# Input ring of the two-layer pre-activation convolution deepened from four to eight slots, with the statistics prefetch, pad writes and next-window schedule re-timed to match

A Trainium2 kernel in raw Bass, reviewed for correctness before it was run.

## The reference

~~~python
import numpy as np
import jax
import jax.numpy as jnp
def _softmax(x, axis=-1):
    return jax.nn.softmax(x, axis=axis)
def _gelu(x):
    return jax.nn.gelu(x, approximate=True)
def _silu(x):
    return jax.nn.silu(x)
def _sigmoid(x):
    return jax.nn.sigmoid(x)
def _layernorm(x, axis=-1, eps=1e-5):
    m = jnp.mean(x, axis=axis, keepdims=True)
    v = jnp.var(x, axis=axis, keepdims=True)
    return (x - m) / jnp.sqrt(v + eps)
def _scatter_add(tgt, idx, src, axis=0):
    return tgt.at[idx].add(src)
def _segment_sum(src, seg, n):
    return jax.ops.segment_sum(src, seg, n)
kernel_name = 'mk_conv_preact_d2_conv_nchw8_71512b'
def setup_inputs(seed: int = 0):
    np.random.seed(seed)
    _w = jnp.asarray
    def _rec_inputs():
        import jax
        import jax.numpy as jnp
        _gk = jax.random.key(seed)
        x = -9.629e-05 + 1 * jax.random.normal(jax.random.fold_in(_gk, 1), (8, 8, 1024, 1024), jnp.float32)
        return x
    x = _rec_inputs()
    def _L0_conv_setup():
        import jax, jax.numpy as jnp
        import numpy as np
        import math
        B, C_IN, C_OUT = (32, 8, 8)
        H, W = (1024, 1024)
        KH, KW = (3, 3)
        STRIDE = 1
        PAD = 1
        key = jax.random.key(seed)
        k1, k2, k3 = jax.random.split(key, 3)
        stdv = math.sqrt(1.0 / (C_IN * KH * KW))
        x = jax.random.normal(k1, (B, C_IN, H, W), dtype=jnp.float32)
        weight = jax.random.uniform(k2, (C_OUT, C_IN, KH, KW), dtype=jnp.float32, minval=-stdv, maxval=stdv)
        bias = jax.random.uniform(k3, (C_OUT,), dtype=jnp.float32, minval=-stdv, maxval=stdv)
        return {'input': x, 'weight': weight, 'bias': bias}
    _L0_conv_all = _L0_conv_setup()
    _L0_conv_in = {k: v for k, v in _L0_conv_all.items() if k in ('weight', 'bias', )}
    del _L0_conv_all
    def _L1_conv_setup():
        import jax, jax.numpy as jnp
        import numpy as np
        key = jax.random.key(seed)
        k1, k2, k3 = jax.random.split(key, 3)
        x = jax.random.normal(k1, (16, 8, 1024, 1024), dtype=jnp.float32)
        weight = jax.random.normal(k2, (8, 8, 3, 3), dtype=jnp.float32) * 0.1
        bias = jax.random.normal(k3, (8,), dtype=jnp.float32) * 0.1
        return {'x': x, 'weight': weight, 'bias': bias}
    _L1_conv_all = _L1_conv_setup()
    _L1_conv_in = {k: v for k, v in _L1_conv_all.items() if k in ('weight', 'bias', )}
    del _L1_conv_all
    return {
        "x": x,
        "L0_conv_weight": _L0_conv_in["weight"],
        "L0_conv_bias": _L0_conv_in["bias"],
        "L1_conv_weight": _L1_conv_in["weight"],
        "L1_conv_bias": _L1_conv_in["bias"],
    }
def reference(x, L0_conv_weight, L0_conv_bias, L1_conv_weight, L1_conv_bias):
    import jax
    import jax.numpy as jnp
    def _L0_conv_ref(input, weight, bias):
        import jax, jax.numpy as jnp
        import numpy as np
        import math
        B, C_IN, C_OUT = (32, 8, 8)
        H, W = (1024, 1024)
        KH, KW = (3, 3)
        STRIDE = 1
        PAD = 1
        out = jax.lax.conv_general_dilated(input, weight, window_strides=(STRIDE, STRIDE), padding=[(PAD, PAD), (PAD, PAD)], dimension_numbers=('NCHW', 'OIHW', 'NCHW'))
        return out + bias[None, :, None, None]
    def _L1_conv_ref(x, weight, bias):
        import jax, jax.numpy as jnp
        import numpy as np
        out = jax.lax.conv_general_dilated(x, weight, window_strides=(1, 1), padding=((1, 1), (1, 1)), dimension_numbers=('NCHW', 'OIHW', 'NCHW'))
        return out + bias[None, :, None, None]
    def _gn(v, G=4, eps=1e-5):
        B_, C_, H_, W_ = v.shape
        g = v.reshape(B_, G, C_ // G, H_, W_)
        m = jnp.mean(g, axis=(2, 3, 4), keepdims=True)
        s = jnp.var(g, axis=(2, 3, 4), keepdims=True)
        return ((g - m) / jnp.sqrt(s + eps)).reshape(v.shape)
    def _ln_c(v, eps=1e-6):
        m = jnp.mean(v, axis=1, keepdims=True)
        s = jnp.var(v, axis=1, keepdims=True)
        return (v - m) / jnp.sqrt(s + eps)
    def _ln_t(v, eps=1e-5):
        m = jnp.mean(v, axis=-1, keepdims=True)
        s = jnp.var(v, axis=-1, keepdims=True)
        return (v - m) / jnp.sqrt(s + eps)
    def _to_tokens(v):
        B_, C_, H_, W_ = v.shape
        return v.reshape(B_, C_, H_ * W_).transpose(0, 2, 1)
    def _from_tokens(t, like):
        B_, C_, H_, W_ = like.shape
        return t.transpose(0, 2, 1).reshape(B_, C_, H_, W_)
    x = x + _L0_conv_ref(_gn(x), L0_conv_weight, L0_conv_bias)
    x = x + _L1_conv_ref(_gn(x), L1_conv_weight, L1_conv_bias)
    return x
_drawn_inputs = setup_inputs
def setup_inputs(seed=0):
    import zlib
    import numpy as np
    out = dict(_drawn_inputs(seed))
    spreads = {}
    factors = {}
    for name, (base, spread) in spreads.items():
        noise = np.random.default_rng([zlib.crc32(name.encode()), seed]).standard_normal(out[name].shape)
        drawn = base * np.exp(spread * noise) if base else spread * noise
        out[name] = jnp.asarray(drawn.astype(out[name].dtype))
    for name, factor in factors.items():
        out[name] = (out[name] * factor).astype(out[name].dtype)
    return out
~~~

## The kernel before

This version passed the check below.

Parts that the change does not touch are left out, as marked.

~~~python
from contextlib import ExitStack
import concourse.bass as bass
from concourse import mybir
F32 = mybir.dt.float32
ALU = mybir.AluOpType
ACT = mybir.ActivationFunctionType
AX_X = mybir.AxisListType.X
P = 128
HALF = P // 2
CH = 8
IMAGES = 8
SIDE = 1024
GROUPS = 4
GROUP_CH = CH // GROUPS
GROUP_SIZE = GROUP_CH * SIDE * SIDE
ROWS = P // CH
EPS = 1e-5
BANK = 512
KW = 3
ROWS_IN = 8
ROWS_OUT = 6
BANDS = 2
UNIT_ROWS = BANDS * ROWS_OUT
UNITS = SIDE // UNIT_ROWS
LAST = UNITS
STEPS = UNITS + 1
LAST_ROW = UNITS * UNIT_ROWS
LAST_ROWS = SIDE - LAST_ROW
LAST_MID = LAST_ROWS - 1
LAST_IN = SIDE - ROWS_IN
PAIRS = IMAGES // 2
BOTH = 2 * GROUPS
RING = 4
HEAD = 5
TRIPS = 15
TAIL = HEAD + TRIPS * RING
VALID = 16
OUT_ROWS = BANDS * ROWS_OUT * CH
STAT_ROWS = 256
X_TRIPS = TRIPS + 1
STATS = 2 * CH * SIDE // STAT_ROWS
STAT_SLOTS = 4
STAT_PARTS = STAT_ROWS * SIDE // P // BANK
PER_GROUP = STATS * STAT_PARTS // BOTH
PAIR = 2 * CH
COLS1 = VALID + CH * ROWS_OUT + VALID
INNER, TOP, BOTTOM = range(3)
FIRST, SECOND, LAST_BAND = range(3)
BLOCKS0 = (((8, 0, 1), (16, 1, 2), (32, 5, 2), (48, 3, 2)),
           ((0, 5, 2), (16, 1, 2), (32, 3, 2)),
           ((16, 5, 2), (48, 7, 1)))
PLACES = ((0, 8, 16, 24, 48, 56, 32, 40), (32, 40, 16, 24, 48, 56, 0, 8))
TAKEN_IN = (range(ROWS_IN), range(1, ROWS_IN), range(LAST_ROWS + 1))
MID_PARTS = 80
assert LAST_ROWS == 4 and TAIL <= UNITS - 18
class Window:
    def __init__(self, w, layer, pair, x_pair=None, x_each=0, x_first=0):
        self.w, self.layer, self.pair = w, layer, pair
        self.parity = w % 2
        self.image = 2 * pair
        self.x_pair, self.x_each, self.x_first = x_pair, x_each, x_first
WINDOWS = (Window(0, 0, 0, 1, 4, 0), Window(1, 0, 1, 2, 2, 0), Window(2, 1, 0, 2, 2, STATS // 2),
           Window(3, 0, 2, 3, 2, 0), Window(4, 1, 1, 3, 2, STATS // 2), Window(5, 0, 3),
           Window(6, 1, 2), Window(7, 1, 3))
def same_layer_before(win):
    return sum(v.layer == win.layer for v in WINDOWS[:win.w])
def x_tiles_before(win):
    return STATS + X_TRIPS * sum(v.x_each for v in WINDOWS[:win.w])
def x_uses_before(win, s):
    return STATS // STAT_SLOTS + X_TRIPS * sum(s < v.x_each for v in WINDOWS[:win.w])
def x_slot(win, j):
    if not win.x_each or j % (RING // win.x_each):
        return None
    return j * win.x_each // RING
class Unit:
    def __init__(self, win, b, k=0):
        self.win, self.b, self.k = win, b, k
        self.last = b == LAST
        self.n = k * RING + b
        self.kind = BOTTOM if self.last else TOP if isinstance(self.n, int) and b == 0 else INNER
        self.bank = b % 2
        at = win.w * STEPS + b
        self.slot, self.turn = at % RING, k + at // RING
        self.count = k * RING + at
        self.layer_count = k * RING + (same_layer_before(win) * STEPS + b)
        at = win.w * UNITS + b
        self.out_slot = RING if self.last else at % RING
        self.out_turn = k + at // RING
    def before(self, d):
        at = self.win.w * STEPS + self.b - d
        if at < 0:
            return None
        w, b = divmod(at, STEPS)
        return Unit(WINDOWS[w], b, self.k) if w == self.win.w else Unit(WINDOWS[w], b)
    def after(self, d):
        w, b = divmod(self.win.w * STEPS + self.b + d, STEPS)
        if w == len(WINDOWS):
            return None
        return Unit(WINDOWS[w], b, self.k) if w == self.win.w else Unit(WINDOWS[w], b)
    def out_before(self):
        if self.last:
            return Unit(WINDOWS[self.win.w - 1], LAST) if self.win.w else None
        at = self.win.w * UNITS + self.b - RING
        if at < 0:
            return None
        w, b = divmod(at, UNITS)
        return Unit(WINDOWS[w], b, self.k) if w == self.win.w else Unit(WINDOWS[w], b)
def last_stores(w):
    return sum(2 if v.layer == 0 else LAST_ROWS for v in WINDOWS[:w])
def in_order(engine, win, step):
    for b in range(HEAD):
        step(Unit(win, b), None)
    with engine.Fori(0, TRIPS) as k:
        for j in range(RING):
            step(Unit(win, HEAD + j, k), (j, k))
    for b in range(TAIL, STEPS):
        step(Unit(win, b), None)
def conv_preact_blocks(nc: bass.Bass, x: bass.AP, taps: bass.AP, bias_in: bass.AP,
                       group_sums: bass.AP, out: bass.AP):
    mid = nc.dram_tensor("mid_dram", (IMAGES, SIDE * CH, SIDE), F32).ap()
    x_rows = x.rearrange("n c h w -> (n c h) w")
    with ExitStack() as ctx:
        def sb(name, shape, dt=F32):
            return ctx.enter_context(nc.sbuf_tensor(name, shape, dt))
        def sem(name):
            return ctx.enter_context(nc.semaphore(name))
        x_tile = sb("x_tile", [P, RING, BANDS, SIDE + 2])
        out_tile = sb("out_tile", [P, RING + 1, 2, SIDE])
        stat_tile = sb("stat_tile", [P, STAT_SLOTS, STAT_PARTS * BANK])
        rows0 = sb("rows0", [P, KW + 1, HALF])
        band0 = sb("band0", [P, KW + 1, 3, HALF])
        rows1 = sb("rows1", [P, 3, KW, HALF])
        band1 = sb("band1", [P, 3, KW, COLS1])
        ident1 = sb("ident1", [P, COLS1])
        same_group = sb("same_group", [P, P])
        bias_col = sb("bias_col", [P, 2])
        one = sb("one", [P, HALF])
        own_group = sb("own_group", [P, 2, 2, BOTH])
        mid_group = sb("mid_group", [P, 3, GROUPS])
# ... lines 140 to 144 left out
        unused = sb("unused", [P, BANK])
        pad = sb("pad", [P, 2, BANDS, 2])
        ones = sb("ones", [P, BANDS, 2])
        bn_x = sb("bn_x", [P, STATS * STAT_PARTS, 6])
        bn_mid = sb("bn_mid", [P, 2, 2, STEPS * 2, 6])
        mv_x = sb("mv_x", [P, BOTH, 2])
        mv_mid = sb("mv_mid", [P, 3, 2, 2])
# ... lines 152 to 156 left out
        rstd = sb("rstd", [P, BOTH])
        newton = sb("newton", [P, BOTH])
        picked = sb("picked", [P, 2, 2, BOTH])
        own_mean = sb("own_mean", [P, 2])
        own_rstd = sb("own_rstd", [P, 2])
        taken = sb("taken", [P, 2])
        conv = ctx.enter_context(nc.psum_tensor("conv", [P, 2, 2, SIDE], F32))
        setup_loaded = sem("setup_loaded")
        SETUP = 16 * (3 * ROWS_IN + sum(len(rows) for rows in TAKEN_IN) + 2)
        bands_zeroed = sem("bands_zeroed")
        constants = sem("constants")
        CONSTANTS = 1 + 2 * (1 + ROWS_OUT) + 5 + 4 * 3
        x_loaded = [sem(f"x_loaded{s}") for s in range(RING)]
        stored = [sem(f"stored{s}") for s in range(RING)]
        stored_last = sem("stored_last")
        stat_loaded = [sem(f"stat_loaded{s}") for s in range(STAT_SLOTS)]
        stat_used = sem("stat_used")
        edge_loaded = sem("edge_loaded")
        first_halo, second_halo = sem("first_halo"), sem("second_halo")
        unit_begun, results_seen = sem("unit_begun"), sem("results_seen")
        conv_done = sem("conv_done")
        evicted_a = sem("evicted_a")
        evicted_v = sem("evicted_v")
        mid_taken = sem("mid_taken")
        mean_share, mean_summed, mean_read = sem("mean_share"), sem("mean_summed"), sem("mean_read")
        var_share, var_summed, var_read = sem("var_share"), sem("var_summed"), sem("var_read")
        root_done = sem("root_done")
        pad_known, pads_written = sem("pad_known"), sem("pads_written")
        taken_known, bias_summed = sem("taken_known"), sem("bias_summed")
        wts_ready = sem("wts_ready")
        chain = sem("chain")
        def row_in(unit, band):
            return LAST_IN if unit.last else unit.n * UNIT_ROWS + ROWS_OUT * band
        def halos_through(unit):
            return same_layer_before(unit.win) * UNITS + unit.n
        AGGREGATE, MEAN, VAR, ROOT, WEIGHTS = (TAIL + RING + d for d in (0, 5, 6, 8, 10))
        BIAS = WEIGHTS + 2
        block = ctx.enter_context(nc.Block())
        @block.sync
        def _(sp):
            def load_stat(pair, t, s, used=None):
                if used is not None:
                    sp.wait_ge(stat_used, used)
                sp.dma_start(stat_tile[:, s],
                             x_rows[bass.ds(t * STAT_ROWS + pair * (2 * CH * SIDE), STAT_ROWS), :]
                             .rearrange("(p a) w -> p (a w)", p=P)).then_inc(stat_loaded[s], 16)
            def window(win):
                def step(unit, in_loop):
                    if not in_loop and unit.b == HEAD - 1:
                        for s in range(win.x_each):
                            load_stat(win.x_pair, win.x_first + s, s,
                                      x_tiles_before(win) + s + 1 - win.x_each)
                    if in_loop and x_slot(win, in_loop[0]) is not None:
                        j, k = in_loop
                        s = x_slot(win, j)
                        load_stat(win.x_pair, k * win.x_each + (win.x_first + s + win.x_each), s,
                                  k * win.x_each + (x_tiles_before(win) + s + 1))
                in_order(sp, win, step)
            for s in range(STAT_SLOTS):
                load_stat(0, s, s)
            with sp.Fori(1, STATS // STAT_SLOTS) as k:
                for s in range(STAT_SLOTS):
                    load_stat(0, k * STAT_SLOTS + s, s, k * STAT_SLOTS + (s + 1 - STAT_SLOTS))
            for win in WINDOWS:
                window(win)
            for s in range(RING):
                sp.wait_ge(stored[s], 32 * len(range(s, len(WINDOWS) * UNITS, RING)))
            sp.wait_ge(stored_last, 16 * last_stores(len(WINDOWS)))
        @block.gpsimd
        def _(pool):
# ... lines 227 to 258 left out
            for region, steps, start, end, first, below in (
# ... lines 260 to 264 left out
                alone(pool.tensor_scalar(part, same_group[start:end, 0:CH:GROUP_CH],
                                         float(ROWS * GROUP_CH * P * steps * SIDE / GROUP_SIZE),
                                         0.0, ALU.mult, ALU.add))
                alone(pool.affine_select(part, part, [[0, GROUPS]], ALU.is_ge, 0.0, -first, 1))
                alone(pool.affine_select(part, part, [[0, GROUPS]], ALU.is_ge, 0.0, below - 1, -1))
            def wait_for_result(unit):
                pool.wait_ge(evicted_a, unit.count + 1)
                pool.sem_inc(results_seen)
                if unit.win.layer == 1:
                    pool.wait_ge(evicted_v, unit.layer_count + 1)
                    pool.sem_inc(results_seen)
            def store(unit):
                win, slot = unit.win, unit.out_slot
                if unit.last and win.layer == 0:
                    both = mid[win.image:win.image + 2].rearrange("n r w -> r n w")
                    first = CH + UNITS * OUT_ROWS
                    for at, part, rows in ((0, PAIR, PAIR), (PAIR, 3 * PAIR, CH)):
                        pool.dma_start(both[first + at:first + at + rows],
                                       out_tile[part:part + rows, slot, :]).then_inc(stored_last, 16)
                    return
                if win.layer == 0:
                    extra = CH if isinstance(unit.n, int) and unit.n == 0 else 0
                    for i in range(2):
                        pool.dma_start(mid[win.image + i, bass.ds(unit.n * OUT_ROWS + (CH - extra),
# ... lines 289 to 292 left out
                pair = out[win.image:win.image + 2].rearrange("n c r w -> (n c) r w")
                if unit.last:
                    for r in range(LAST_ROWS):
                        pool.dma_start(pair[:, LAST_ROW + r, :],
                                       out_tile[VALID + r:VALID + OUT_ROWS:ROWS_OUT, slot, 0]) \
                          .then_inc(stored_last, 16)
                    return
                for band in range(BANDS):
                    row = unit.n * UNIT_ROWS + band * ROWS_OUT
                    pool.dma_start(pair[:, bass.ds(row, ROWS_OUT), :],
                                   out_tile[VALID:VALID + OUT_ROWS, slot, band]) \
                        .then_inc(stored[slot], 16)
            pads = [0]
            def write_pads(unit):
                pads[0] += 1
                earlier = unit.before(RING)
                if earlier is not None:
                    pool.wait_ge(conv_done, earlier.count + 1)
                pool.tensor_copy(x_tile[:, unit.slot, :, 0:SIDE + 2:SIDE + 1],
                                 pad[:, unit.win.parity]).then_inc(pads_written, 1)
            def copy_first_halo(unit):
                earlier = unit.before(1)
                pool.wait_ge(x_loaded[earlier.slot], (earlier.turn + 1) * 32)
                pool.sem_inc(results_seen)
                pool.wait_ge(pads_written, pads[0])
                pool.tensor_copy(x_tile[0:PAIR, unit.slot, :, 1:SIDE + 1],
                                 x_tile[HALF:HALF + PAIR, earlier.slot, :, 1:SIDE + 1]) \
                    .then_inc(first_halo, 1)
            pool.wait_ge(pad_known, 1)
            for b in range(RING):
                write_pads(Unit(WINDOWS[0], b))
            for win in WINDOWS:
                def step(unit, in_loop):
                    wait_for_result(unit)
                    store(unit)
                    following = unit.after(RING)
                    if following is not None and following.b < RING and not in_loop \
                            and following.win is not win:
                        if following.b == 0:
                            pool.wait_ge(pad_known, following.win.w + 1)
                        if win.layer == 1:
                            halo = unit if unit.last else unit.after(1)
                            pool.wait_ge(first_halo, halos_through(halo))
                        write_pads(following)
                    following = unit.after(2)
                    if following is not None and following.win.layer == 1 and following.b:
                        copy_first_halo(following)
                in_order(pool, win, step)
        @block.scalar
        def _(act):
            act.dma_start(bias_col[:, :], bias_in).then_inc(setup_loaded, 16)
            act.dma_start(same_group[:, :], group_sums[:, 0, :]).then_inc(setup_loaded, 16)
            act.wait_ge(bands_zeroed, 1)
            for r in range(ROWS_IN):
                lo, hi = max(r - 1, 0), min(r + 2, ROWS_IN)
# ... lines 348 to 357 left out
            def evict(unit):
                win, slot, bank = unit.win, unit.out_slot, unit.bank
                act.wait_ge(conv_done, unit.count + 1)
                earlier = unit.out_before()
                if earlier is not None:
                    if unit.last:
                        act.wait_ge(stored_last, 16 * last_stores(win.w))
                    else:
                        act.wait_ge(stored[slot], unit.out_turn * 32)
                    if earlier.win.layer == 0:
                        act.wait_ge(mid_taken, earlier.layer_count + 1)
                if win.layer == 0:
                    parts = HALF if unit.last else P
                    for i in range(2):
                        last = act.activation(out_tile[0:parts, slot, i], conv[0:parts, bank, i],
                                              ACT.Identity,
                                              bias=bias0[0:parts, win.parity, int(unit.last),
                                                         i:i + 1])
                else:
                    last = act.activation(out_tile[:, slot, 0], conv[:, bank, 0], ACT.Identity,
                                          bias=bias1[:, win.parity, unit.kind:unit.kind + 1])
                last.then_inc(evicted_a, 1)
            def load(unit):
                win, slot = unit.win, unit.slot
                if win.layer == 0 and not unit.last:
                    for band in range(BANDS):
                        rows = x[win.image:win.image + 2, :, bass.ds(row_in(unit, band), ROWS_IN), :]
                        act.dma_start(x_tile[:, slot, band, 1:SIDE + 1],
                                      rows.rearrange("n c r w -> (n c) r w")) \
                            .then_inc(x_loaded[slot], 16)
                    return
                if win.layer == 0:
                    for i in range(2):
                        act.dma_start(x_tile[HALF * i:HALF * (i + 1), slot, 0, 1:SIDE + 1],
                                      x[win.image + i, :, LAST_IN:SIDE, :]) \
                            .then_inc(x_loaded[slot], 16)
                    return
                def load_rows(part, first, rows, done):
                    both = mid[win.image:win.image + 2, bass.ds(first, rows), :]
                    act.dma_start(x_tile[part:part + rows, slot, :, 1:SIDE + 1],
                                  both.rearrange("n r w -> r n w")).then_inc(done, 16)
                first = unit.n * OUT_ROWS + CH
                if unit.last:
                    load_rows(PAIR, first, PAIR, x_loaded[slot])
                    load_rows(3 * PAIR, first + PAIR, CH, x_loaded[slot])
                    return
                if unit.kind == TOP:
                    load_rows(CH, 0, CH, edge_loaded)
                load_rows(VALID, first, MID_PARTS, x_loaded[slot])
                load_rows(P - PAIR, first + MID_PARTS, PAIR, x_loaded[slot])
            def copy_second_halo(unit):
                act.wait_ge(x_loaded[unit.slot], (unit.turn + 1) * 32)
                act.activation(x_tile[HALF + HALF // 2:HALF + HALF // 2 + PAIR, unit.slot, :,
                                      1:SIDE + 1],
                               x_tile[HALF // 2:HALF // 2 + PAIR, unit.slot, :, 1:SIDE + 1],
                               ACT.Identity).then_inc(second_halo, 1)
            def wait_for_mid(win):
                done = next(v.w for v in WINDOWS if v.layer == 0 and v.pair == win.pair) + 1
                for s in range(RING):
                    act.wait_ge(stored[s], 32 * len(range(s, done * UNITS, RING)))
                act.wait_ge(stored_last, 16 * last_stores(done))
            def take_root(n):
                act.wait_ge(var_read, n + 1)
                act.activation(root[:, :], var[:, :], ACT.Sqrt).then_inc(root_done, 1)
            for b in range(RING):
                load(Unit(WINDOWS[0], b))
            take_root(0)
            for win in WINDOWS:
                act.wait_ge(wts_ready, win.w + 1)
                def step(unit, in_loop):
                    if not in_loop and unit.b == ROOT and win.w + 1 < len(WINDOWS):
                        take_root(win.w + 1)
                    evict(unit)
                    following = unit.after(RING)
                    if following is not None:
                        if following.b == 0 and following.win.layer == 1:
                            wait_for_mid(following.win)
                        neighbour = unit.after(1)
                        if win.layer == 1 and neighbour is not None and neighbour.win is win:
                            act.wait_ge(first_halo, halos_through(neighbour))
                        load(following)
                    following = unit.after(2)
                    if following is not None and following.win.layer == 1 and not following.last:
                        copy_second_halo(following)
                in_order(act, win, step)
        @block.tensor
        def _(pe):
            def mean_sum(n, bank):
                pe.wait_ge(mean_share, n + 1)
                regions = 1 if WINDOWS[n].layer == 0 else 3
                for region in range(regions):
                    last = nc.tensor.matmul(conv[:, bank, 1, BANK:BANK + BOTH], average[:, :],
# ... lines 450 to 452 left out
            def var_sum(n, bank):
                pe.wait_ge(var_share, n + 1)
                regions = 1 if WINDOWS[n].layer == 0 else 3
                for region in range(regions):
                    last = nc.tensor.matmul(conv[:, bank, 1, BANK:BANK + BOTH], average[:, :],
# ... lines 458 to 462 left out
            def bias_sum(n, bank):
                pe.wait_ge(taken_known, n + 1)
                if WINDOWS[n].layer == 0:
                    for kind, band, layout in ((0, 0, FIRST), (0, 1, SECOND), (1, 0, LAST_BAND)):
                        for i in range(2):
# ... lines 468 to 470 left out
                            for kw in range(KW):
                                last = nc.tensor.matmul(to, band0[half, kw, layout],
                                                        taken[half, 0:1], start=(kw == 0),
                                                        stop=(kw == KW - 1))
                else:
                    for kind in range(3):
                        for i in range(2):
# ... lines 478 to 484 left out
                last.then_inc(bias_summed, 1)
            def wait_for_bank(earlier):
                pe.wait_ge(evicted_a, earlier.count + 1)
                if earlier.win.layer == 1:
                    pe.wait_ge(evicted_v, earlier.layer_count + 1)
            def convolve(unit, read=None):
                win, slot, bank = unit.win, unit.slot, unit.bank
                pe.wait_ge(x_loaded[slot], (unit.turn + 1) * 32)
                if win.layer == 1:
                    if unit.kind == TOP:
                        pe.wait_ge(edge_loaded, 16 * (same_layer_before(win) + 1))
                    else:
                        pe.wait_ge(first_halo, halos_through(unit))
                    if not unit.last:
                        pe.wait_ge(second_halo, halos_through(unit) + 1)
                if isinstance(unit.n, int) and unit.n < RING:
                    pe.wait_ge(pads_written, win.w * RING + unit.n + 1)
                pe.sem_inc(unit_begun)
                for c in range(0, SIDE, BANK):
                    if c and read is not None:
                        pe.wait_ge(*read)
                    for kw in range(KW):
                        for half in range(1 if unit.last and win.layer else 2):
                            for middle in range(1 if unit.last and not win.layer else 2):
                                if win.layer == 0:
                                    i, band = half, middle
                                    weights = wts0[HALF * i:HALF * (i + 1), win.parity, kw,
                                                   LAST_BAND if unit.last else band]
                                    to = conv[HALF * band:HALF * (band + 1), bank, i, c:c + BANK]
                                else:
                                    band, i = half, middle
                                    weights = wts1[HALF * band:HALF * (band + 1), win.parity, i,
                                                   INNER if band else unit.kind, kw, own(i)]
                                    to = conv[HALF * i:HALF * (i + 1), bank, band, c:c + BANK]
                                last = nc.tensor.matmul(
                                    to, weights,
                                    x_tile[HALF * half:HALF * (half + 1), slot, middle,
                                           c + kw:c + kw + BANK],
                                    start=(kw == 0), stop=(kw == KW - 1))
                last.then_inc(conv_done, 1)
            pe.wait_ge(setup_loaded, SETUP)
            pe.wait_ge(constants, CONSTANTS)
            mean_sum(0, 0)
            var_sum(0, 1)
            bias_sum(0, 0)
            for win in WINDOWS:
                pe.wait_ge(wts_ready, win.w + 1)
                def step(unit, in_loop):
                    earlier = unit.before(2)
                    if earlier is not None:
                        wait_for_bank(earlier)
                    read = None
                    if not in_loop and win.w + 1 < len(WINDOWS):
                        if unit.b == MEAN:
                            mean_sum(win.w + 1, unit.bank)
                            read = mean_read, win.w + 2
                        if unit.b == VAR:
                            var_sum(win.w + 1, unit.bank)
                            read = var_read, win.w + 2
# ... lines 544 to 546 left out
                    convolve(unit, read)
                in_order(pe, win, step)
        @block.vector
        def _(dve):
# ... lines 551 to 554 left out
            def wait_for_all():
                dve.wait_ge(chain, steps[0])
            def take_x(t, s):
                for q in range(STAT_PARTS):
                    last = dve.bn_stats(
# ... lines 560 to 562 left out
            def take_mid(unit):
                parts = HALF if unit.last else P
                dve.wait_ge(evicted_a, unit.count + 1)
                for i in range(2):
                    for h in range(SIDE // BANK):
                        last = dve.bn_stats(
                            bn_mid[0:parts, unit.win.pair % 2, i, bass.ds(unit.n * 2 + h, 1), :]
# ... lines 570 to 572 left out
            def evict(unit):
# ... lines 574 to 576 left out
                win, slot, bank = unit.win, unit.out_slot, unit.bank
                dve.wait_ge(conv_done, unit.count + 1)
                earlier = unit.out_before()
                if earlier is not None:
                    dve.wait_ge(stored[slot], unit.out_turn * 32)
                    if earlier.win.layer == 0:
                        dve.wait_ge(mid_taken, earlier.layer_count + 1)
                dve.tensor_scalar(out_tile[:, slot, 1], conv[:, bank, 1],
                                  bias1[:, win.parity, INNER:INNER + 1], None, ALU.add) \
# ... lines 586 to 590 left out
            def aggregate_mid(of, region, i):
                first, end = ((0, 2 * UNITS), (2 * UNITS, 2 * STEPS), (0, 2))[region]
                return dve.bn_aggr(mv_mid[:, region, i, :],
                                   bn_mid[:, of.pair % 2, i, first:end, :]
                                   .rearrange("p a b -> p (a b)"))
            def mean_shares(n):
                of = WINDOWS[n]
                wait_for_all()
                if of.layer == 0:
# ... lines 600 to 607 left out
            def var_shares(n, bank):
                of = WINDOWS[n]
                dve.wait_ge(mean_summed, n + 1)
                after_all(dve.tensor_copy(mean[:, :], conv[:, bank, 1, BANK:BANK + BOTH]))
# ... lines 612 to 643 left out
            def make_weights(n):
                win = WINDOWS[n]
                layer, parity = win.layer, win.parity
                dve.wait_ge(root_done, n + 1)
# ... lines 648 to 674 left out
                if layer == 0:
# ... lines 676 to 678 left out
                    dve.tensor_tensor(wts0[:, parity, 1], wts0[:, parity, 1], band0[:, KW], ALU.add)
                else:
                    for i in range(2):
                        last = dve.tensor_scalar(wts1[:, parity, i], band1[:, :, :, :],
# ... lines 683 to 689 left out
            def make_bias(n, bank):
                win = WINDOWS[n]
                dve.wait_ge(bias_summed, n + 1)
                if win.layer == 0:
                    for kind, parts in ((0, P), (1, HALF)):
                        for i in range(2):
                            last = dve.tensor_scalar(bias0[0:parts, win.parity, kind, i:i + 1],
                                                     conv[0:parts, bank, i,
                                                          BANK + kind:BANK + kind + 1],
                                                     bias_col[0:parts, 0:1], None, ALU.add)
                else:
                    last = dve.tensor_copy(bias1[:, win.parity], conv[:, bank, 0, BANK:BANK + 3])
                last.then_inc(wts_ready, 1)
# ... lines 703 to 716 left out
            after_all(last)
            with dve.Fori(0, STATS // STAT_SLOTS) as k:
                for s in range(STAT_SLOTS):
                    dve.wait_ge(stat_loaded[s], (k + 1) * 16)
                    take_x(k * STAT_SLOTS + s, s)
            dve.wait_ge(stat_used, STATS)
            for g in range(BOTH):
                last = aggregate_x(g)
# ... lines 725 to 743 left out
            for win in WINDOWS:
                n = win.w + 1
                following = WINDOWS[n] if n < len(WINDOWS) else None
                def prepare(b):
                    if following is None:
                        return
                    at = b - AGGREGATE
                    if 0 <= at < 4:
                        if at == 0:
                            if following.layer == 0:
                                dve.wait_ge(stat_used, x_tiles_before(following))
                            else:
                                dve.wait_ge(mid_taken, (following.pair + 1) * STEPS)
                        if following.layer == 0:
                            for g in range(2 * at, 2 * at + 2):
                                last = aggregate_x(g)
                        elif at < 2:
                            last = aggregate_mid(following, 0, at)
                        else:
                            aggregate_mid(following, at - 1, 0)
                            last = aggregate_mid(following, at - 1, 1)
                        after_all(last)
                        if at == 3:
                            mean_shares(n)
                    if b == MEAN:
                        var_shares(n, b % 2)
                    if b == VAR:
                        variance(n, b % 2)
                    if b == WEIGHTS:
                        make_weights(n)
                    if b == BIAS:
                        make_bias(n, b % 2)
                def step(unit, in_loop):
                    if not in_loop:
                        prepare(unit.b)
                    j, k = in_loop or (unit.b - TAIL, TRIPS)
                    if 0 <= j < RING and x_slot(win, j) is not None:
                        s = x_slot(win, j)
                        dve.wait_ge(stat_loaded[s], (k + (x_uses_before(win, s) + 1)) * 16)
                        take_x(k * win.x_each + (win.x_first + s), s)
                    if win.layer:
                        evict(unit)
                    else:
                        take_mid(unit)
                in_order(dve, win, step)
def _taps(weight, np):
    return np.transpose(np.asarray(weight)[:, :, ::-1, :], (1, 3, 2, 0)).reshape(CH, KW, -1)
def _group_sums(np):
    channel, row = np.arange(P) % CH, np.arange(P) // CH
    same = (channel[:, None] // GROUP_CH) == (channel[None, :] // GROUP_CH)
    inner = (row >= 1) & (row <= ROWS - 2)
    parts = (same / (ROWS * GROUP_CH), same * inner[:, None] / GROUP_SIZE,
# ... lines 796 to 798 left out
def kernel(x, L0_conv_weight, L0_conv_bias, L1_conv_weight, L1_conv_bias):
# ... lines 800 to 803 left out
    arrays = {
# ... lines 805 to 807 left out
        "bias_dram": np.ascontiguousarray(np.tile(biases, (ROWS, 1))),
# ... lines 809 to 811 left out
    args = [nc.dram_tensor(name, a.shape, mybir.dt.from_np(a.dtype), kind="ExternalInput").ap()
            for name, a in arrays.items()]
    out = nc.dram_tensor("out_dram", (IMAGES, CH, SIDE, SIDE), F32, kind="ExternalOutput").ap()
# ... lines 815 to 818 left out
~~~

## The change

The input tile `x_tile` gets eight slots (`X_RING`) instead of four, so ScalarE can issue the load of a unit eight units ahead of its convolution. Output slots stay at four, and the runtime loop body is unrolled to eight units with seven trips. The statistics stream keeps four slots, but each window that prefetches now consumes four or eight tiles per trip and always prefetches four tiles ahead. Pad columns are written for eight units per window: four at the end of the previous window and four at the start of the current one. The steps that prepare the next window's mean, variance, root and weights are packed closer together.

~~~diff
--- before.py
+++ after.py
@@ -30,11 +30,12 @@
 LAST_IN = SIDE - ROWS_IN
 PAIRS = IMAGES // 2
 BOTH = 2 * GROUPS
 RING = 4
-HEAD = 5
-TRIPS = 15
-TAIL = HEAD + TRIPS * RING
+X_RING = 8
+HEAD = X_RING + 1
+TRIPS = 7
+TAIL = HEAD + TRIPS * X_RING
 VALID = 16
 OUT_ROWS = BANDS * ROWS_OUT * CH
 STAT_ROWS = 256
 X_TRIPS = TRIPS + 1
@@ -58,35 +59,33 @@
         self.w, self.layer, self.pair = w, layer, pair
         self.parity = w % 2
         self.image = 2 * pair
         self.x_pair, self.x_each, self.x_first = x_pair, x_each, x_first
-WINDOWS = (Window(0, 0, 0, 1, 4, 0), Window(1, 0, 1, 2, 2, 0), Window(2, 1, 0, 2, 2, STATS // 2),
-           Window(3, 0, 2, 3, 2, 0), Window(4, 1, 1, 3, 2, STATS // 2), Window(5, 0, 3),
+WINDOWS = (Window(0, 0, 0, 1, 8, 0), Window(1, 0, 1, 2, 4, 0), Window(2, 1, 0, 2, 4, STATS // 2),
+           Window(3, 0, 2, 3, 4, 0), Window(4, 1, 1, 3, 4, STATS // 2), Window(5, 0, 3),
            Window(6, 1, 2), Window(7, 1, 3))
 def same_layer_before(win):
     return sum(v.layer == win.layer for v in WINDOWS[:win.w])
 def x_tiles_before(win):
     return STATS + X_TRIPS * sum(v.x_each for v in WINDOWS[:win.w])
-def x_uses_before(win, s):
-    return STATS // STAT_SLOTS + X_TRIPS * sum(s < v.x_each for v in WINDOWS[:win.w])
-def x_slot(win, j):
-    if not win.x_each or j % (RING // win.x_each):
+def x_tile_of(win, j):
+    if not win.x_each or j % (X_RING // win.x_each):
         return None
-    return j * win.x_each // RING
+    return j * win.x_each // X_RING
 class Unit:
     def __init__(self, win, b, k=0):
         self.win, self.b, self.k = win, b, k
         self.last = b == LAST
-        self.n = k * RING + b
+        self.n = k * X_RING + b
         self.kind = BOTTOM if self.last else TOP if isinstance(self.n, int) and b == 0 else INNER
         self.bank = b % 2
         at = win.w * STEPS + b
-        self.slot, self.turn = at % RING, k + at // RING
-        self.count = k * RING + at
-        self.layer_count = k * RING + (same_layer_before(win) * STEPS + b)
+        self.slot, self.turn = at % X_RING, k + at // X_RING
+        self.count = k * X_RING + at
+        self.layer_count = k * X_RING + (same_layer_before(win) * STEPS + b)
         at = win.w * UNITS + b
         self.out_slot = RING if self.last else at % RING
-        self.out_turn = k + at // RING
+        self.out_turn = k * (X_RING // RING) + at // RING
     def before(self, d):
         at = self.win.w * STEPS + self.b - d
         if at < 0:
             return None
@@ -110,9 +109,9 @@
 def in_order(engine, win, step):
     for b in range(HEAD):
         step(Unit(win, b), None)
     with engine.Fori(0, TRIPS) as k:
-        for j in range(RING):
+        for j in range(X_RING):
             step(Unit(win, HEAD + j, k), (j, k))
     for b in range(TAIL, STEPS):
         step(Unit(win, b), None)
 def conv_preact_blocks(nc: bass.Bass, x: bass.AP, taps: bass.AP, bias_in: bass.AP,
@@ -123,9 +122,9 @@
         def sb(name, shape, dt=F32):
             return ctx.enter_context(nc.sbuf_tensor(name, shape, dt))
         def sem(name):
             return ctx.enter_context(nc.semaphore(name))
-        x_tile = sb("x_tile", [P, RING, BANDS, SIDE + 2])
+        x_tile = sb("x_tile", [P, X_RING, BANDS, SIDE + 2])
         out_tile = sb("out_tile", [P, RING + 1, 2, SIDE])
         stat_tile = sb("stat_tile", [P, STAT_SLOTS, STAT_PARTS * BANK])
         rows0 = sb("rows0", [P, KW + 1, HALF])
         band0 = sb("band0", [P, KW + 1, 3, HALF])
@@ -165,9 +164,9 @@
         SETUP = 16 * (3 * ROWS_IN + sum(len(rows) for rows in TAKEN_IN) + 2)
         bands_zeroed = sem("bands_zeroed")
         constants = sem("constants")
         CONSTANTS = 1 + 2 * (1 + ROWS_OUT) + 5 + 4 * 3
-        x_loaded = [sem(f"x_loaded{s}") for s in range(RING)]
+        x_loaded = [sem(f"x_loaded{s}") for s in range(X_RING)]
         stored = [sem(f"stored{s}") for s in range(RING)]
         stored_last = sem("stored_last")
         stat_loaded = [sem(f"stat_loaded{s}") for s in range(STAT_SLOTS)]
         stat_used = sem("stat_used")
@@ -188,9 +187,9 @@
         def row_in(unit, band):
             return LAST_IN if unit.last else unit.n * UNIT_ROWS + ROWS_OUT * band
         def halos_through(unit):
             return same_layer_before(unit.win) * UNITS + unit.n
-        AGGREGATE, MEAN, VAR, ROOT, WEIGHTS = (TAIL + RING + d for d in (0, 5, 6, 8, 10))
+        AGGREGATE, MEAN, VAR, ROOT, WEIGHTS = (TAIL + X_RING + d for d in (0, 4, 5, 6, 7))
         BIAS = WEIGHTS + 2
         block = ctx.enter_context(nc.Block())
         @block.sync
         def _(sp):
@@ -201,17 +200,18 @@
                              x_rows[bass.ds(t * STAT_ROWS + pair * (2 * CH * SIDE), STAT_ROWS), :]
                              .rearrange("(p a) w -> p (a w)", p=P)).then_inc(stat_loaded[s], 16)
             def window(win):
                 def step(unit, in_loop):
-                    if not in_loop and unit.b == HEAD - 1:
-                        for s in range(win.x_each):
-                            load_stat(win.x_pair, win.x_first + s, s,
-                                      x_tiles_before(win) + s + 1 - win.x_each)
-                    if in_loop and x_slot(win, in_loop[0]) is not None:
-                        j, k = in_loop
-                        s = x_slot(win, j)
-                        load_stat(win.x_pair, k * win.x_each + (win.x_first + s + win.x_each), s,
-                                  k * win.x_each + (x_tiles_before(win) + s + 1))
+                    if not in_loop and unit.b == HEAD - 1 and win.x_each:
+                        for i in range(STAT_SLOTS):
+                            load_stat(win.x_pair, win.x_first + i, i,
+                                      x_tiles_before(win) + i + 1 - STAT_SLOTS)
+                    j, k = in_loop or (unit.b - TAIL, TRIPS)
+                    i = x_tile_of(win, j) if 0 <= j < X_RING else None
+                    if i is not None and (in_loop or i + STAT_SLOTS < win.x_each):
+                        load_stat(win.x_pair, k * win.x_each + (win.x_first + i + STAT_SLOTS),
+                                  i % STAT_SLOTS,
+                                  k * win.x_each + (x_tiles_before(win) + i + 1))
                 in_order(sp, win, step)
             for s in range(STAT_SLOTS):
                 load_stat(0, s, s)
             with sp.Fori(1, STATS // STAT_SLOTS) as k:
@@ -301,12 +301,12 @@
                     row = unit.n * UNIT_ROWS + band * ROWS_OUT
                     pool.dma_start(pair[:, bass.ds(row, ROWS_OUT), :],
                                    out_tile[VALID:VALID + OUT_ROWS, slot, band]) \
                         .then_inc(stored[slot], 16)
-            pads = [0]
+            pads, copied = [0], [0]
             def write_pads(unit):
                 pads[0] += 1
-                earlier = unit.before(RING)
+                earlier = unit.before(X_RING)
                 if earlier is not None:
                     pool.wait_ge(conv_done, earlier.count + 1)
                 pool.tensor_copy(x_tile[:, unit.slot, :, 0:SIDE + 2:SIDE + 1],
                                  pad[:, unit.win.parity]).then_inc(pads_written, 1)
@@ -317,23 +317,24 @@
                 pool.wait_ge(pads_written, pads[0])
                 pool.tensor_copy(x_tile[0:PAIR, unit.slot, :, 1:SIDE + 1],
                                  x_tile[HALF:HALF + PAIR, earlier.slot, :, 1:SIDE + 1]) \
                     .then_inc(first_halo, 1)
+                if isinstance(unit.n, int):
+                    copied[0] = halos_through(unit)
             pool.wait_ge(pad_known, 1)
-            for b in range(RING):
+            for b in range(X_RING):
                 write_pads(Unit(WINDOWS[0], b))
             for win in WINDOWS:
                 def step(unit, in_loop):
                     wait_for_result(unit)
                     store(unit)
                     following = unit.after(RING)
-                    if following is not None and following.b < RING and not in_loop \
-                            and following.win is not win:
+                    if following is not None and following.b < X_RING and not in_loop \
+                            and (following.win is not win or win.w):
                         if following.b == 0:
                             pool.wait_ge(pad_known, following.win.w + 1)
-                        if win.layer == 1:
-                            halo = unit if unit.last else unit.after(1)
-                            pool.wait_ge(first_halo, halos_through(halo))
+                        if copied[0]:
+                            pool.wait_ge(first_halo, copied[0])
                         write_pads(following)
                     following = unit.after(2)
                     if following is not None and following.win.layer == 1 and following.b:
                         copy_first_halo(following)
@@ -418,18 +419,18 @@
                 act.wait_ge(stored_last, 16 * last_stores(done))
             def take_root(n):
                 act.wait_ge(var_read, n + 1)
                 act.activation(root[:, :], var[:, :], ACT.Sqrt).then_inc(root_done, 1)
-            for b in range(RING):
+            for b in range(X_RING):
                 load(Unit(WINDOWS[0], b))
             take_root(0)
             for win in WINDOWS:
                 act.wait_ge(wts_ready, win.w + 1)
                 def step(unit, in_loop):
                     if not in_loop and unit.b == ROOT and win.w + 1 < len(WINDOWS):
                         take_root(win.w + 1)
                     evict(unit)
-                    following = unit.after(RING)
+                    following = unit.after(X_RING)
                     if following is not None:
                         if following.b == 0 and following.win.layer == 1:
                             wait_for_mid(following.win)
                         neighbour = unit.after(1)
@@ -496,10 +497,10 @@
                     else:
                         pe.wait_ge(first_halo, halos_through(unit))
                     if not unit.last:
                         pe.wait_ge(second_halo, halos_through(unit) + 1)
-                if isinstance(unit.n, int) and unit.n < RING:
-                    pe.wait_ge(pads_written, win.w * RING + unit.n + 1)
+                if isinstance(unit.n, int) and unit.n < X_RING:
+                    pe.wait_ge(pads_written, win.w * X_RING + unit.n + 1)
                 pe.sem_inc(unit_begun)
                 for c in range(0, SIDE, BANK):
                     if c and read is not None:
                         pe.wait_ge(*read)
@@ -776,12 +777,14 @@
                 def step(unit, in_loop):
                     if not in_loop:
                         prepare(unit.b)
                     j, k = in_loop or (unit.b - TAIL, TRIPS)
-                    if 0 <= j < RING and x_slot(win, j) is not None:
-                        s = x_slot(win, j)
-                        dve.wait_ge(stat_loaded[s], (k + (x_uses_before(win, s) + 1)) * 16)
-                        take_x(k * win.x_each + (win.x_first + s), s)
+                    i = x_tile_of(win, j) if 0 <= j < X_RING else None
+                    if i is not None:
+                        s = i % STAT_SLOTS
+                        turn = (x_tiles_before(win) + i) // STAT_SLOTS + 1
+                        dve.wait_ge(stat_loaded[s], (k * (win.x_each // STAT_SLOTS) + turn) * 16)
+                        take_x(k * win.x_each + (win.x_first + i), s)
                     if win.layer:
                         evict(unit)
                     else:
                         take_mid(unit)
~~~

## The check

The check is the build for the chip, then a run in the instruction-level simulator with its race detector on. The run must end, and the outputs must be finite and agree with the reference within bounds. The ways it can end:

A. it passes
B. a data race: two accesses to the same memory (SBUF, PSUM or DRAM) that nothing orders, a PSUM bank conflict among them
C. a semaphore race: a wait that different increments can meet, or an increment or clear that is not ordered with a wait and can change what the wait sees
D. deadlock or hang: instructions wait on each other for ever, whether the build finds the cycle, the simulator stops, or the run times out
E. NaN or inf turns up in an output or on the way
F. wrong values: finite, but they differ from the reference by more than the check allows
G. a read of memory that was never written or still holds another tile's data, or an access out of bounds
H. the build refuses the kernel: no space, an operand or instruction that the hardware rules do not allow, or a check of the builder such as low-precision accumulation
I. the chip stops the program with an error

## The review, before the run

**Constants.** `HEAD` = 9, `TRIPS` = 7 and `TAIL` = 65, so the assert `TAIL <= UNITS - 18` holds (65 ≤ 67). `x_tile` grows to 8·2·1026·4 = 65,664 bytes per partition. With `out_tile` (40,960), `stat_tile` (32,768), the visible small tiles and an estimate for the hidden ones, the total is about 192,000 bytes. The SBUF page gives about 208 KiB usable.

**Unit arithmetic.** One trip advances eight units, so `at % X_RING` and `at % RING` are both fixed per body position. `turn` is `k + at // 8`, and `out_turn` is `k * 2 + at // 4`. `count` and `layer_count` advance by 8. `before(8)` from the first loop unit gives b = 1. `after(8)` from the last gives n = 72. Neither leaves the window.

**x_tile reload.** ScalarE loads unit b+8 after `evict(unit)` has waited for `conv_done` of b, the slot's previous user. In layer 1 it also waits `first_halo` for b+1, the only other cross-engine reader of that slot. Each slot gets 32 increments per turn, and the next load cannot start before the previous wait was met. `wait_for_mid` moves from step 82 to step 78, but it always names a window that is already finished (1, 2, 4 and 6 windows done).

**Pads.** Window 0 writes eight up front. Later windows write 0–3 at steps 82–85 and 4–7 at their own steps 0–3. The n-th pad of window w is therefore number 8w+n+1, which is exactly PE's wait. `earlier = unit.before(X_RING)` is the slot's last user. `win.w` being 0 stops window 0 from repeating pads 4–7. The eight slots are all covered by `HEAD` units, where `n` is an int.

**Pad and halo order on GpSimd.** `copied[0]` is not updated inside the loop. In a layer 1 window steps 65–81 refresh it before the first pad at step 82, where it names the halo of unit 83, already issued. At window 2 step 0 it is 1, the copy issued at window 1 step 85. It never names a future copy.

**Statistics.** Tile totals are 64, 32, 32, 32 and 32, and `x_tiles_before` runs 64, 128, 160, 192, 224, 256. Tile G+4 is loaded after `stat_used` ≥ G+1, into the same slot. For window 0 the loop loads up to tile 59 and the tail loads 60–63. For `x_each` = 4 the last trip loads 28–31 and the tail loads nothing. The DVE wait is (G // 4 + 1)·16 in every case. The last tile falls at step 72, and `AGGREGATE` is 73.

**Next-window preparation.** This area deserves the least trust, because the gaps shrink to one step: shares at 76, MEAN 77, VAR 78, ROOT 79, WEIGHTS 80, BIAS 82.
- PE at 77 needs `mean_share`, which DVE gives before its own step-76 eviction.
- The second half of convolution 77 needs `mean_read`, from DVE at the start of step 77.
- PE at 78 needs `var_share`, from the same DVE call, and unit 76 evicted.
- ScalarE at 79 needs `var_read`, from DVE at 78.
- DVE at 80 needs `root_done`, which ScalarE gives before evicting 79.
- GpSimd at 82 needs `pad_known`, from DVE at 80.

No edge points back to a later step, so there is no cycle. PE and DVE both derive the bank from b, and the sums sit in the 512-column half that `read` protects, so the first-half matmuls use another PSUM bank.

**Pad source.** `pad[:, parity]` is rewritten at step 80 of the next window. All eight reads of it precede convolution 7 of the current one through `pads_written`.

**Uninitialised reads and numerics.** Window 0 fills both bands of all eight slots before layer 1 reads any stale rows. The arithmetic is unchanged.

The remaining doubts are hidden lines and register use in the doubled loop bodies.

A 82%, B 5%, C 2%, D 4%, E 1%, F 2%, G 1%, H 3%, I 0%

Forecast: A

## The result

The version passed the check. It also gave the right result on a Trainium2 chip.

## An earlier try

An earlier version of this change deadlocked:

~~~text
DeadlockException: Deadlock detected!
simulate(): machine quiescent with 5 timeline(s) still parked — deadlock:
  core 0 I-11395: parked on SemWait { wait: SyncWait { sync_type: semaphore, id: 122, ant_name: Some("first_halo"), wait_mode: sem_ge_imm, wait_value: Some(80), wait_reg: None }, receive_overhead_ns: 12 }
  core 0 I-1718: parked on SemWait { wait: SyncWait { sync_type: semaphore, id: 137, ant_name: Some("pad_known"), wait_mode: sem_ge_imm, wait_value: Some(4), wait_reg: None }, receive_overhead_ns: 8 }
  core 0 I-19580: parked on SemWait { wait: SyncWait { sync_type: semaphore, id: 126, ant_name: Some("conv_done"), wait_mode: sem_ge_imm, wait_value: Some(253), wait_reg: None }, receive_overhead_ns: 11 }
  core 0 I-21698: parked on SemWait { wait: SyncWait { sync_type: semaphore, id: 120, ant_name: Some("stat_used"), wait_mode: sem_ge_reg, wait_value: None, wait_reg: Some("SP_tmp_407") }, receive_overhead_ns: 0 }
  core 0 I-5615: parked on SemWait { wait: SyncWait { sync_type: semaphore, id: 122, ant_name: Some("first_halo"), wait_mode: sem_ge_imm, wait_value: Some(80), wait_reg: None }, receive_overhead_ns: 4 }
  Core 0: PL waits for DVE, DVE waits for PE, PE waits for PL.
[cut]
~~~

From that version to this one:

~~~diff
--- before.py
+++ after.py
@@ -182,19 +182,19 @@
         root_done = sem("root_done")
         pad_known, pads_written = sem("pad_known"), sem("pads_written")
         taken_known, bias_summed = sem("taken_known"), sem("bias_summed")
         wts_ready = sem("wts_ready")
         chain = sem("chain")
         def row_in(unit, band):
             return LAST_IN if unit.last else unit.n * UNIT_ROWS + ROWS_OUT * band
         def halos_through(unit):
             return same_layer_before(unit.win) * UNITS + unit.n
-        AGGREGATE, MEAN, VAR, ROOT, WEIGHTS = (TAIL + X_RING + d for d in (0, 4, 5, 7, 8))
+        AGGREGATE, MEAN, VAR, ROOT, WEIGHTS = (TAIL + X_RING + d for d in (0, 4, 5, 6, 7))
         BIAS = WEIGHTS + 2
         block = ctx.enter_context(nc.Block())
         @block.sync
         def _(sp):
             def load_stat(pair, t, s, used=None):
                 if used is not None:
                     sp.wait_ge(stat_used, used)
                 sp.dma_start(stat_tile[:, s],
                              x_rows[bass.ds(t * STAT_ROWS + pair * (2 * CH * SIDE), STAT_ROWS), :]
@@ -296,49 +296,50 @@
                         pool.dma_start(pair[:, LAST_ROW + r, :],
                                        out_tile[VALID + r:VALID + OUT_ROWS:ROWS_OUT, slot, 0]) \
                           .then_inc(stored_last, 16)
                     return
                 for band in range(BANDS):
                     row = unit.n * UNIT_ROWS + band * ROWS_OUT
                     pool.dma_start(pair[:, bass.ds(row, ROWS_OUT), :],
                                    out_tile[VALID:VALID + OUT_ROWS, slot, band]) \
                         .then_inc(stored[slot], 16)
-            pads = [0]
+            pads, copied = [0], [0]
             def write_pads(unit):
                 pads[0] += 1
                 earlier = unit.before(X_RING)
                 if earlier is not None:
                     pool.wait_ge(conv_done, earlier.count + 1)
                 pool.tensor_copy(x_tile[:, unit.slot, :, 0:SIDE + 2:SIDE + 1],
                                  pad[:, unit.win.parity]).then_inc(pads_written, 1)
             def copy_first_halo(unit):
                 earlier = unit.before(1)
                 pool.wait_ge(x_loaded[earlier.slot], (earlier.turn + 1) * 32)
                 pool.sem_inc(results_seen)
                 pool.wait_ge(pads_written, pads[0])
                 pool.tensor_copy(x_tile[0:PAIR, unit.slot, :, 1:SIDE + 1],
                                  x_tile[HALF:HALF + PAIR, earlier.slot, :, 1:SIDE + 1]) \
                     .then_inc(first_halo, 1)
+                if isinstance(unit.n, int):
+                    copied[0] = halos_through(unit)
             pool.wait_ge(pad_known, 1)
             for b in range(X_RING):
                 write_pads(Unit(WINDOWS[0], b))
             for win in WINDOWS:
                 def step(unit, in_loop):
                     wait_for_result(unit)
                     store(unit)
-                    following = unit.after(X_RING)
+                    following = unit.after(RING)
                     if following is not None and following.b < X_RING and not in_loop \
-                            and following.win is not win:
+                            and (following.win is not win or win.w):
                         if following.b == 0:
                             pool.wait_ge(pad_known, following.win.w + 1)
-                        if win.layer == 1:
-                            halo = unit if unit.last else unit.after(1)
-                            pool.wait_ge(first_halo, halos_through(halo))
+                        if copied[0]:
+                            pool.wait_ge(first_halo, copied[0])
                         write_pads(following)
                     following = unit.after(2)
                     if following is not None and following.win.layer == 1 and following.b:
                         copy_first_halo(following)
                 in_order(pool, win, step)
         @block.scalar
         def _(act):
             act.dma_start(bias_col[:, :], bias_in).then_inc(setup_loaded, 16)
             act.dma_start(same_group[:, :], group_sums[:, 0, :]).then_inc(setup_loaded, 16)
~~~

## Which parts matter

Each of these was run through the same check:

- the change without its part at lines 114 to 169 (from `for j in range(RING):`) of the kernel before: was refused by the build ("IndexError: index 4 for dimension 1 is out of range [0, 4) for [128, 4, 2, 1026]. Note bass does not support negative indexing. /   line 818, in kernel: conv_preact_blocks(nc, *args, out) /   line 225, in conv_preact_blocks: @block.gpsimd")
- the change without its part at lines 321 to 422 (from `pool.wait_ge(pad_known, 1)`) of the kernel before: deadlocked ("DeadlockException: Deadlock detected! / simulate(): machine quiescent with 17 timeline(s) still parked — deadlock: /   core 0 I-17583: parked on SemWait { wait: SyncWait { sync_type: semaphore, id: 127, ant_name: Some("evicted_a"), wait_mode: sem_ge_imm, wait_value: Some(5), wait_reg: None }, receive_overhead_ns: 7 }")

## Why

**The pad and halo cycle.** The earlier try decides this place. `pad_known` ≥ 4 means GpSimd was preparing window 3 from inside window 2. With `following = unit.after(X_RING)`, window 3's unit 0 comes up at step 78, since 78 + 8 = 86 = `STEPS`.

In GpSimd's code order that wait stands before the same step's `copy_first_halo(following)`, which makes halo 80. DVE was parked on `conv_done` 253 = 2·86 + 80 + 1, the eviction of unit 80. `make_weights` came after that, at step 81. `make_bias` is printed whole and increments only `wts_ready`, so the omitted lines of `make_weights` are the likely source of `pad_known`.

Convolution 80 needs `first_halo` ≥ 80. Two timelines stood on that value, which by the code are PE at unit 80 and ScalarE after evicting unit 79. So GpSimd waited for DVE, DVE for PE, and PE for GpSimd.

In the passing version `following = unit.after(RING)` puts the wait at step 82, and `WEIGHTS` is 80. Of the halos, only 84 and later queue behind the wait. DVE reaches step 80 once unit 79 is evicted. `root_done` comes from ScalarE at step 79, before `evict(unit)`. Neither needs a halo beyond 79, and GpSimd copied that one at step 77.

**Which half of the fix was needed.** By hand count, either half alone breaks this cycle. With the wait still at 78 and weights at 80, halo 79 suffices. With the wait at 82 and weights at 81, halo 80 is already out. Neither was run alone.

**Pad counts.** PE waits for `pads_written` ≥ `win.w * X_RING + unit.n + 1`. Window 0 writes eight pads first. Each later window gets four at steps 82–85 of the window before, and four at its own steps 0–3 through `or win.w`.

Restoring the part from line 321 brings back four initial pads and no more until the next window. Unit 4 then asks for 5 of 4. That run parked on `evicted_a` 5, the eviction of unit 4, which fits, although PE's own wait is not printed. That part also covers the number of initial loads, so the run does not isolate the pads.

**Ring size.** The run without lines 114–169 was refused with index 4 in a dimension of 4. The eight slots in `x_tile` must come with the eight initial units.

**Slot reuse.** ScalarE loads `unit.after(X_RING)` into the slot of `unit`. It does so after `evict(unit)` has met `conv_done`, and in layer 1 after `first_halo` for the neighbour. Those cover PE's reads and GpSimd's halo read. A distance larger than the ring could write a slot whose convolution is not yet known to be done.

**Halo wait before pads.** `copied[0]` holds an int only. It is stale during the runtime loop, but pads are written only outside it, and in a layer 1 window steps 65–81 refresh it to the halo of unit 83 before step 82. In a layer 0 window it keeps an earlier value until step 85. At window 2 step 0 it is 1, the copy issued at window 1 step 85. It never names a copy issued later.

**Statistics.** Tile G goes to slot G mod 4, and `turn` is G // 4 + 1. Where a window prefetches, `x_each` is 8 or 4 and its total is 64 or 32, all multiples of four, so `k * (win.x_each // STAT_SLOTS)` stays exact. In window 0 the loop loads up to tile 59 and the tail loads 60–63. Dropping the tail loads would leave DVE waiting for tile 60 (not run).

**Not settled.** No run isolates the one-step gaps at 77 and 78, the `copied` wait or the statistics formulas. They rest on the passing run and the counts.

## On a chip

This version also gave the right result on a Trainium2 chip, so what stays open is timing that one run need not meet, such as GpSimd cores running past each other between consecutive instructions. The Trainium skill's "GPSIMD Engine Reference" says such instructions are not a barrier between cores. The code guards the pad and halo copies with explicit waits on `pads_written` and `first_halo`.

## The review in hindsight

The forecast was right. The deciding step was listing the preparation edges by step number, above all "GpSimd at 82 needs `pad_known`, from DVE at 80", and concluding that no edge points to a later step. With the earlier try's numbers the same list gives a wait at 78 on a value from 81, which fails the test.

One thing was left unsaid there. The review did not say what queues behind that wait in GpSimd's own stream. The halo copy for b+2 follows it in the same step, and that is what turned a late `pad_known` into a cycle. Adding that DVE's step 80 needs no halo beyond 79 would have made the argument explicit.

A small slip: "The last tile falls at step 72" holds only for window 0. With four tiles per trip the last is at step 71, which is also before 73.

## What to carry to other kernels

When a prefetch distance grows, a wait tied to it can move earlier in its engine's stream, where it holds back everything queued behind it. List what follows the wait in that stream, and check that the producer of the awaited value needs none of it, directly or through another engine, with step numbers on every engine. When a ring is deepened, change the buffer, the initial fills, the refill distance and the waiter's count together; restoring one part here gave a refused build, and restoring another gave a deadlock.
